# A change to a kernel

A Trainium2 kernel in raw Bass. Each change is traced through the code before it is run; then its result is given, and at the end why.

## The inputs

From the reference program:

~~~python
kernel_name = 'mk_cond_seq_d4_seqx_r4_5c7849'
~~~

The reference program's inputs, by name, type and shape:

~~~text
x: float32 [16, 256, 256]
cond_1024: float32 [16, 256]
mask_BxSxSx11_ik0: int32 [16, 256, 256, 11]
L0_cond_Wm: float32 [256, 1536]
L0_cond_bm: float32 [1536]
L0_cond_Lam_re: float32 [64]
L0_cond_Lam_im: float32 [64]
L0_cond_B_re: float32 [64, 256]
L0_cond_B_im: float32 [64, 256]
L0_cond_C_re: float32 [256, 64]
L0_cond_C_im: float32 [256, 64]
L0_cond_D_diag: float32 [256]
L0_cond_log_step: float32 [64]
L0_cond_Wc: float32 [256, 512]
L0_cond_bc: float32 [512]
L0_cond_W1: float32 [256, 1024]
L0_cond_b1: float32 [1024]
L0_cond_W2: float32 [1024, 256]
L0_cond_b2: float32 [256]
L1_cond_W_self: float32 [256, 512]
L1_cond_b_self: float32 [256]
L1_cond_w_bias: float32 [11]
L1_cond_b_bias: float32 []
L1_cond_Wq: float32 [2, 256, 256]
L1_cond_bq: float32 [2, 256]
L1_cond_Wk: float32 [2, 256, 256]
L1_cond_bk: float32 [2, 256]
L1_cond_Wout: float32 [2, 16, 16, 256]
L1_cond_bout: float32 [2, 256]
L2_cond_ada_w: float32 [256, 1536]
L2_cond_ada_b: float32 [1536]
L2_cond_ssm_w1: float32 [256, 256]
L2_cond_ssm_b1: float32 [256]
L2_cond_ssm_w2: float32 [256, 256]
L2_cond_ssm_b2: float32 [256]
L2_cond_ff_w1: float32 [256, 512]
L2_cond_ff_b1: float32 [512]
L2_cond_ff_w2: float32 [512, 256]
L2_cond_ff_b2: float32 [256]
L3_cond_norm1_w: float32 [256]
L3_cond_film1_w: float32 [256, 512]
L3_cond_film1_b: float32 [512]
L3_cond_q_w: float32 [256, 256]
L3_cond_q_b: float32 [256]
L3_cond_k_w: float32 [256, 256]
L3_cond_k_b: float32 [256]
L3_cond_v_w: float32 [256, 256]
L3_cond_v_b: float32 [256]
L3_cond_proj_w: float32 [256, 256]
L3_cond_proj_b: float32 [256]
L3_cond_norm2_w: float32 [256]
L3_cond_film2_w: float32 [256, 512]
L3_cond_film2_b: float32 [512]
L3_cond_mlp_w1: float32 [256, 1024]
L3_cond_mlp_b1: float32 [1024]
L3_cond_mlp_w2: float32 [1024, 256]
L3_cond_mlp_b2: float32 [256]
~~~

## The kernel

This version passes the check below. Parts that the changes do not touch are left out, as marked.

~~~python
from contextlib import ExitStack
import numpy as np
import concourse.bass as bass
from concourse import mybir
ALU = mybir.AluOpType
ACT = mybir.ActivationFunctionType
AX = mybir.AxisListType
F32 = mybir.dt.float32
BF16 = mybir.dt.bfloat16
I32 = mybir.dt.int32
P = 128
B = 16
NTOK = 256
T = NTOK // P
D = 256
K = D // P
STATES = 64
HEADS, DH, NONGT, LABELS = 16, 16, 20, 11
HPC = 4
CH = HEADS // HPC
HPK = P // DH
# ... lines 22 to 32 left out
NMOD = K * len(MOD)
NMOD0, NMOD2, NMOD3 = K * len(MOD0), K * len(MOD2), K * len(MOD3)
# ... lines 35 to 44 left out
BIASED = ["ff0", "ssm", "ff2"]
GATES = ["s5", "ff0", "ssm", "ff2"]
MLPS = {
    "ff0": (1024, ACT.Gelu_apprx_tanh, "layer", 1e-5),
    "ssm": (256, ACT.Gelu, "layer", 1e-6),
    "ff2": (512, ACT.Gelu_apprx_tanh, "layer", 1e-6),
    "ff3": (1024, ACT.Gelu, "rms", 1e-6),
}
# ... lines 53 to 59 stand in the diff
        def sb(name, shape, dt=F32):
            return ctx.enter_context(nc.sbuf_tensor(name, shape, dt))
        def sem(name):
            return ctx.enter_context(nc.semaphore(name))
        PS = [ctx.enter_context(nc.psum_tensor(f"bank{i}", [P, 512], F32)) for i in range(8)]
        X = sb("X", [P, B * T, D])
# ... lines 66 to 70 left out
        mod = sb("mod", [P, NMOD, B])
# ... lines 72 to 74 left out
        ident = sb("ident", [P, P])
        ident_b = sb("ident_b", [P, P], BF16)
# ... lines 77 to 79 left out
        wmod23 = arena[:, K * NMOD0 * P:].rearrange("p (k n) -> p k n", k=K)
        s5_inT = sb("s5_inT", [P, 2, K, P])
        s5_out = sb("s5_out", [P, 2, D])
        s5_diag = sb("s5_diag", [P, K, P])
# ... lines 84 to 89 left out
        W1 = {n: sb(f"{n}_w1", [P, K, MLPS[n][0]]) for n in MLPS}
        W2 = {n: sb(f"{n}_w2", [P, MLPS[n][0] // P, D]) for n in MLPS}
# ... lines 92 to 104 left out
        hT = sb("hT", [P, 2, K, NTOK])
# ... lines 106 to 110 left out
        s5_in = exT[:, 0, :, :]
# ... lines 112 to 115 left out
        gate_rows = W2["ff3"][0:B, :, :].rearrange("b (g a) d -> b g a d", a=2)
# ... lines 117 to 119 left out
        zc = gT[:, :, 4, :]
        zs = gT[:, :, 5, :]
# ... lines 122 to 145 left out
        nz = sb("nz", [P, 2, T], BF16)
# ... lines 147 to 161 left out
        L = {n: sem(f"loaded_{n}") for n in ("small", "x0", "x", "wmod0", "s5", "wmod23", "w_gat", "w_att")}
        LW = {n: sem(f"loaded_{n}") for n in MLPS}
        consts_done = sem("consts_done")
# ... lines 165 to 170 left out
        s5_in_ready = sem("s5_in_ready")
        s5_inT_psum = sem("s5_inT_psum")
        s5_ready = sem("s5_ready")
        mod23_psum = sem("mod23_psum")
        gates0_ready = sem("gates0_ready")
        gates2_ready = sem("gates2_ready")
# ... lines 177 to 179 left out
        S = {}
# ... lines 181 to 198 left out
        s5 = {k: sem(f"s5_{k}") for k in
                                ("bu_psum", "bu_ready", "rot_ready", "scan_ready", "zs_ready", "zc_ready")}
        ga = {k: sem(f"gat_{k}") for k in
                                ("adj_used", "adj_w", "lab", "cnt", "pen", "cb", "xs_ready", "nz_ready", "nz_psum",
                                 "sf_psum", "sfA_ready", "sfT_ready", "kvrep_ready", "q_psum", "q_ready", "k_psum",
                                 "KB_ready", "v_psum", "VB_ready", "s_psum", "s_biased", "smax_done", "s_shifted",
                                 "exp_done", "ssum_done", "srec_done", "w_ready", "wT_psum", "wT_ready", "bias_done")}
# ... lines 206 to 213 left out
        def wait_x(eng, n, b):
            if n == "s5":
                if isinstance(b, int) and b < 2:
                    eng.wait_ge(L["x0"], 16)
                else:
                    eng.wait_ge(L["x"], 16 * (B // 2 - 1))
# ... lines 220 to 235 left out
        def after(b, lag):
            return not isinstance(b, int) or b >= lag
        def before_end(b, ahead):
            return not isinstance(b, int) or b + ahead < B
        @block.sync
        def _(sp):
            def load(dst, src, s):
                sp.dma_start(dst, src).then_inc(s, 16)
            load(cols[:, :], A["cols"], L["small"])
            load(cond[:, :, :], A["cond"], L["small"])
            load(rows[:, :], A["rows"].partition_broadcast(P), L["small"])
# ... lines 247 to 262 stand in the diff
            def load_gate(n, g):
                def one(b, par):
# ... lines 265 to 267 left out
                    sp.dma_start(gates[:, par, :, :].rearrange("p a d -> p (a d)"),
                                 src.broadcast_to([P, 2 * D])).then_inc(gate_loaded[par], 16)
                steps(sp, one)
            sp.wait_ge(gates0_ready, 1)
            sp.dma_start(gate_dram[:, 0:4 * D], gate_rows[:, 0:2, :, :].rearrange("b g a d -> b (g a d)"))\
# ... lines 273 to 275 left out
            sp.wait_ge(gates2_ready, 1)
# ... lines 277 to 292 left out
            sp.wait_ge(S["ff0"]["x_ready"], B)
# ... lines 294 to 297 left out
            def store(b, par):
                sp.wait_ge(S["ff3"]["x_ready"], b + 1)
                if isinstance(b, int):
                    sp.dma_start(ov[:, 2 * b:2 * b + 2, :], X[:, 2 * b:2 * b + 2, :]).then_inc(stored, 16)
                else:
                    sp.dma_start(ov[:, bass.ds(b * 2, 2), :], X[:, bass.ds(b * 2, 2), :]).then_inc(stored, 16)
# ... lines 304 to 306 left out
        def _(pool):
            pool.memset(ident[:, :], 0.0).then_inc(const_step, 1)
            pool.memset(ident_b[:, :], 0.0).then_inc(const_step, 1)
# ... lines 310 to 321 left out
            pool.affine_select(out=head_mask[:, :, :], in_=head_mask[:, :, :], compare_op=ALU.is_ge, fill=0.0,
                               base=DH - 1, pattern=[[DH, HPK], [0, NONGT]], channel_multiplier=-1)\
                .then_inc(consts_done, 1)
            pool.affine_select(out=v_mask[:, :, :], in_=v_mask[:, :, :], compare_op=ALU.is_ge, fill=0.0,
                               base=NONGT - 1, pattern=[[NONGT, HPC], [0, DH]], channel_multiplier=-1)\
                .then_inc(consts_done, 1)
# ... lines 328 to 332 left out
            def add_bias(n, b, par):
                pool.wait_ge(S[n]["out_read"], b + 1)
                pool.tensor_tensor(upd[:, par, :, :], upd[:, par, :, :],
                                   gates[:, par, 1:2, :].broadcast_to([P, T, D]), ALU.add).then_inc(S[n]["upd_ready"], 1)
            def s5_step(b, par):
                pool.wait_ge(s5["bu_ready"], 2 * (b + 1))
# ... lines 339 to 341 left out
                if after(b, 2):
                    pool.wait_ge(S["s5"]["out_psum"], b - 1)
                pool.tensor_tensor(zc[:, par, :], zst[:, par, :], cosT[:, :], ALU.mult).then_inc(s5["zc_ready"], 1)
            def begin(n):
                if n in NORMS:
                    inv_std(n, 0, 0)
                    inv_std(n, 1, 1)
# ... lines 349 to 380 left out
        def _(act):
            act.wait_ge(L["small"], 16 * 5)
# ... lines 383 to 389 left out
            def modulate(n, b, par):
                s, j = S[n], NORMED.index(n)
# ... lines 392 to 398 stand in the diff
                        .then_inc(s["hT_ready"], 1)
            def hidden(n, b, par):
                s, (H, fn, _, _) = S[n], MLPS[n]
                banks = H // P // 2
                if after(b, 2):
                    act.wait_ge(s["out_psum"], b - 1)
                for j in range(banks):
                    act.wait_ge(s["hid_psum"], b * banks + (j + 1))
                    bank = PS[2 + hid_bank(banks, par, j)]
                    for i in range(2):
                        m = 2 * j + i
                        act.activation(gT[:, par, m, :], bank[:, i * NTOK:(i + 1) * NTOK], fn,
                                       bias=col(f"{n}_b1", m)).then_inc(s["hid_ready"], 1)
            def gat_copy(b, par):
                wait_x(act, "gat", b)
                if not after(b, 2):
                    act.wait_ge(prev("gat")["xT_psum"], B)
                if after(b, 2):
                    act.wait_ge(S["gat"]["xT_psum"], b - 1)
                    act.wait_ge(ga["nz_ready"], b - 1)
                for t in range(T):
                    act.activation(xn[:, par, t, :], X[:, bass.ds(b * 2 + t, 1), :].rearrange("p o d -> p (o d)"),
                                   ACT.Copy, accum_out=rsum[:, par, t:t + 1]).then_inc(ga["xs_ready"], 1)
            def gat_xT(b, par):
                act.wait_ge(S["gat"]["xT_psum"], b + 1)
                if after(b, 2):
                    act.wait_ge(ga["sf_psum"], b - 1)
                act.activation(hT[:, par, :, :].rearrange("p k n -> p (k n)"), PS[0][:, :], ACT.Copy)\
                    .then_inc(S["gat"]["hT_ready"], 1)
            def gat_self(b, par):
                act.wait_ge(ga["sf_psum"], b + 1)
                if after(b, 1):
                    act.wait_ge(ga["sfT_ready"], K * b)
                for k in range(K):
                    act.activation(sfA[:, k, :], PS[2][:, k * NTOK:(k + 1) * NTOK], ACT.Identity,
                                   bias=col("b_self", k)).then_inc(ga["sfA_ready"], 1)
            def gat_q(b, par):
                if after(b, 2):
                    act.wait_ge(ga["s_psum"], T * (b - 1))
                for d in range(2):
                    act.wait_ge(ga["q_psum"], 2 * b + (d + 1))
                    for k in range(K):
                        act.activation(QT[par][:, d, k, :], PS[3 - d][:, k * NTOK:(k + 1) * NTOK], ACT.Identity,
                                       bias=col("bq", 2 * d + k)).then_inc(ga["q_ready"], 1)
# ... lines 443 to 447 left out
            def gat_wT(b, par, t):
                if after(b, 1) and t == 0:
                    act.wait_ge(S["gat"]["out_psum"], b)
                for d in range(2):
                    act.wait_ge(ga["wT_psum"], 4 * b + (2 * t + d + 1))
                    act.activation(wT[0:HPC * NONGT, t, d, :], PS[7 - 7 * d][0:HPC * NONGT, :], ACT.Copy)\
                        .then_inc(ga["wT_ready"], 1)
            def att_qk(b, par):
                for m, (ready, psum, dst, bank, bias) in enumerate(
                        ((at["q_ready"], at["q_psum"], qT, PS[2], "q_b"), (at["k_ready"], at["k_psum"], kT, PS[3], "k_b"))):
                    act.wait_ge(psum, b + 1)
                    if after(b, 2) and m == 0:
                        act.wait_ge(at["s_psum"], b - 1)
                    for k in range(K):
                        act.activation(dst[:, par, k, :], bank[:, k * NTOK:(k + 1) * NTOK], ACT.Identity,
                                       bias=col(bias, k)).then_inc(ready, 1)
# ... lines 464 to 472 left out
            def begin(n):
                if n == "s5":
                    act.wait_ge(mod0_ready, 1)
                    modulate(n, 0, 0)
                if n == "gat":
                    act.wait_ge(mod23_psum, 2)
                    gat_copy(0, 0)
                    gat_copy(1, 1)
# ... lines 481 to 486 stand in the diff
                    att_qk(0, 0)
                def one(b, par):
                    if n == "s5" and before_end(b, 1):
                        modulate(n, b + 1, 1 - par)
                    if n in MLPS:
# ... lines 492 to 506 stand in the diff
                        att_exp(b, par)
                        if before_end(b, 1):
                            att_qk(b + 1, 1 - par)
                steps(act, one)
                if follow:
                    begin(follow)
            begin("s5")
# ... lines 514 to 516 left out
        def _(pe):
            def group(dst, pairs, inc=None):
                for i, (l, r) in enumerate(pairs):
# ... lines 520 to 525 stand in the diff
                group(PS[2][:, j * B:(j + 1) * B],
                      [(wmod0[:, k, j * P:(j + 1) * P], cond[:, k, :]) for k in range(K)])
            for g, name in enumerate(("gate_a", "gate_ff")):
# ... lines 529 to 548 stand in the diff
                    if n == "att" and after(b, 2):
                        pe.wait_ge(at["exT_ready"], b - 1)
                    if prev(n) is S["gat"] and not after(b, 1):
                        pe.wait_ge(ga["wT_ready"], 4 * B)
                for k in range(K):
                    for t in range(T):
# ... lines 555 to 568 stand in the diff
                elif n != "s5":
                    pe.wait_ge(prev(n)["out_read"], B)
                return PS[6 + par]
            def s5_in_mm(b, par):
                s = S["s5"]
# ... lines 574 to 597 stand in the diff
                pe.wait_ge(s["hT_ready"], K * (b + 1))
                for j in range(banks):
# ... lines 600 to 603 left out
                    for i in range(2):
                        m = 2 * j + i
                        group(PS[2 + hid_bank(banks, par, j)][:, i * NTOK:(i + 1) * NTOK],
                              [(W1[n][:, k, m * P:(m + 1) * P], hT[:, par, k, :]) for k in range(K)],
                              s["hid_psum"] if i else None)
            def down(n, b, par):
                s, H = S[n], MLPS[n][0]
                M = H // P
                bank = out_bank(n, b, par)
# ... lines 613 to 618 left out
            def gat_self(b, par):
                pe.wait_ge(S["gat"]["hT_ready"], b + 1)
                if after(b, 1):
                    pe.wait_ge(ga["q_ready"], 4 * b)
                for m in range(K):
                    group(PS[2][:, m * NTOK:(m + 1) * NTOK],
                          [(w_gat[:, k, m * P:(m + 1) * P], hT[:, par, k, :]) for k in range(K)],
                          ga["sf_psum"] if m == K - 1 else None)
            def gat_q(b, par, d):
                pe.wait_ge(ga["sfT_ready"], K * (b + 1))
                if d == 0 and after(b, 1):
                    pe.wait_ge(ga["VB_ready"], b)
                for m in range(K):
                    a = (1 + d) * D + m * P
                    group(PS[3 - d][:, m * NTOK:(m + 1) * NTOK],
                          [(w_gat[:, k, a:a + P], sfT[par][:, k, :]) for k in range(K)],
                          ga["q_psum"] if m == K - 1 else None)
            def gat_k(b, par):
                for d in range(2):
                    for m in range(K):
                        g = 2 * d + m
                        a = (3 + d) * D + m * P
                        group(PS[1][:, 256 + g * NONGT:256 + (g + 1) * NONGT],
                              [(w_gat[:, k, a:a + P], sfT[par][:, k, 0:NONGT]) for k in range(K)],
                              ga["k_psum"] if g == 3 else None)
            def gat_v(b, par):
                pe.wait_ge(ga["kvrep_ready"], b + 1)
                pe.wait_ge(ga["q_ready"], 4 * b + 2)
                group(PS[3][0:HPC * NONGT, :],
                      [(kvrep[:, k, :, :].rearrange("p h m -> p (h m)"), w_gat[:, k, 5 * D:7 * D]) for k in range(K)],
                      ga["v_psum"])
            def gat_scores(b, par, t):
                if t == 0:
                    pe.wait_ge(ga["KB_ready"], 4 * (b + 1))
# ... lines 653 to 657 left out
                for d in range(2):
                    for k in range(K):
                        mm = pe.matmul(PS[4 + d][:, k * HPK * NONGT:(k + 1) * HPK * NONGT],
# ... lines 661 to 663 left out
                mm.then_inc(ga["s_psum"], 1)
            def gat_wT(b, par, t):
                pe.wait_ge(ga["w_ready"], T * b + (t + 1))
                for d in range(2):
                    bank = PS[7 - 7 * d]
                    if t:
                        pe.wait_ge(ga["wT_ready"], 4 * b + (2 * t + d - 1))
                    elif not d:
                        if after(b, 1):
# ... lines 673 to 678 stand in the diff
                                          prb[t][:, h0:h0 + HPC, :].rearrange("p h m -> p (h m)"), ident[:, :])
                    tr.then_inc(ga["wT_psum"], 1)
            def gat_out(b, par):
                if after(b, 1):
                    pe.wait_ge(S["gat"]["out_read"], b)
                else:
                    pe.wait_ge(prev("gat")["out_read"], B)
                pe.wait_ge(ga["VB_ready"], b + 1)
                for t in range(T):
                    pe.wait_ge(ga["wT_ready"], 4 * b + (2 * t + 2))
                    for k in range(K):
                        pe.matmul(PS[6][:, t * D + k * P:t * D + (k + 1) * P], sfT[par][:, k, t * P:(t + 1) * P],
                                  ident[:, :], start=(k == 0), stop=False, skip_group_check=True)
                    for d in range(2):
                        for c in range(CH):
                            mm = pe.matmul(PS[6][:, t * D + c * HPC * DH:t * D + (c + 1) * HPC * DH],
                                           wT[0:HPC * NONGT, t, d, c * P:(c + 1) * P],
# ... lines 696 to 702 stand in the diff
                        pe.wait_ge(ready, K * b)
                    for m in range(K):
                        a = i * D + m * P
# ... lines 706 to 711 stand in the diff
                    pe.wait_ge(ws_ready, 2)
                for t in range(T):
                    group(PS[5][:, t * D:(t + 1) * D],
                          [(hT[:, par, k, t * P:(t + 1) * P], w_vp[:, k, :]) for k in range(K)],
                          at["v_psum"] if t == T - 1 else None)
# ... lines 717 to 725 left out
            def att_exT(b, par):
                pe.wait_ge(at["exp_done"], T * (b + 1))
                for m in range(T):
                    for t in range(T):
                        tr = pe.transpose(PS[par][:, m * NTOK + t * P:m * NTOK + (t + 1) * P],
                                          ex[:, par, t, m * P:(m + 1) * P], ident[:, :])
                tr.then_inc(at["exT_psum"], 1)
            def att_out(b, par):
                bank = out_bank("att", b, par)
                pe.wait_ge(at["v_ready"], b + 1)
                pe.wait_ge(at["exT_ready"], b + 1)
                for t in range(T):
                    group(bank[:, t * D:(t + 1) * D],
                          [(exT[:, par, m, t * P:(t + 1) * P], vp[:, par, m, :]) for m in range(T)],
# ... lines 740 to 761 stand in the diff
                           for k in range(K)])
                group(PS[5][:, 0:D], [(col("v_b", k).broadcast_to([P, P]), w_att[:, k, 3 * D:4 * D]) for k in range(K)],
                      ws_psum)
            def begin(n):
                transposes(n, 0, 0)
            def phase(n, follow):
                if n == "s5":
                    pe.wait_ge(s5_ready, 1)
                if n in MLPS:
                    pe.wait_ge(LW[n], 32)
# ... lines 772 to 784 stand in the diff
                            s5_in_mm(b, par)
                        else:
# ... lines 787 to 818 stand in the diff
                    begin(follow)
                last = (B - 1) % 2
                if n == "s5":
                    s5_out_mm(B - 1, last)
                elif n in MLPS:
                    down(n, B - 1, last)
                elif n == "gat":
                    gat_out(B - 1, last)
                else:
                    att_out(B - 1, last)
# ... lines 829 to 836 stand in the diff
            def link(ins):
                chain[0] += 1
                ins.then_inc(setup_step, 1)
                dve.wait_ge(setup_step, chain[0])
# ... lines 841 to 848 left out
            def s5_scalars():
                dve.wait_ge(L["small"], 16 * 5)
# ... lines 851 to 861 left out
            def s5_setup():
# ... lines 863 to 879 left out
                dve.wait_ge(L["s5"], 16)
                link(ts(s5_tmp[:, 0, :], s5_bc[:, 0, :], c(20)))
                link(ts(s5_tmp[:, 1, :], s5_bc[:, 0, :], c(23)))
                stt(s5_in[:, 0, :], s5_bc[:, 1, :], c(24), s5_tmp[:, 0, :], ALU.mult, ALU.add).then_inc(s5_in_ready, 1)
                stt(s5_in[:, 1, :], s5_bc[:, 1, :], c(25), s5_tmp[:, 1, :], ALU.mult, ALU.add).then_inc(s5_in_ready, 1)
                link(ts(s5_out[:, 0, :], s5_bc[:, 2, :], c(26)))
                link(ts(s5_out[:, 1, :], s5_bc[:, 3, :], -2.0))
                dve.wait_ge(consts_done, 2)
# ... lines 888 to 907 left out
                dve.wait_ge(s5_inT_psum, 1)
                dve.tensor_copy(s5_inT[:, :, :, :].rearrange("p i k n -> p (i k n)"), PS[4][:, :])\
                   .then_inc(s5_ready, 1)
# ... lines 911 to 931 left out
                link(dve.reciprocal(sig[:, :, :], sig[:, :, :]))
                dve.tensor_tensor(cond_silu[:, :, :], cond[:, :, :], sig[:, :, :], ALU.mult).then_inc(silu_ready, 1)
# ... lines 934 to 944 stand in the diff
                v = lambda name: mod[:, MOD[name]:MOD[name] + K, :]
                for name, sc_, sh in (("ssm", "scale_msa", "shift_msa"), ("ff2", "scale_mlp", "shift_mlp")):
# ... lines 947 to 949 left out
                for name, w, sc_, sh in (("att", "norm1_w", "film1_scale", "film1_shift"),
                                         ("ff3", "norm2_w", "film2_scale", "film2_shift")):
                    j, a = NORMED.index(name), COLS[w][0]
                    link(stt(MS[:, j, :, :], v(sc_), 1.0, cols[:, a:a + K].unsqueeze(2).broadcast_to([P, K, B]),
# ... lines 954 to 959 stand in the diff
            def statistics(n, b, par):
                s, (kind, eps) = S[n], NORMS[n]
                wait_x(dve, n, b)
                for t in range(T):
                    dve.bn_stats(stats[:, par, t, :], X[:, bass.ds(b * 2 + t, 1), :].rearrange("p o d -> p (o d)"))\
# ... lines 965 to 996 left out
            def modulate(n, b, par):
# ... lines 998 to 1004 left out
                for k in range(K):
                    ts(hT[:, par, k, :], PS[par][:, k * NTOK:(k + 1) * NTOK], MS[:, j, k, bass.ds(b, 1)],
                       MH[:, j, k, bass.ds(b, 1)], ALU.mult, ALU.add).then_inc(s["hT_ready"], 1)
            def gate(n, b, par):
                s = S[n]
                dve.wait_ge(s["out_psum"], b + 1)
# ... lines 1011 to 1023 left out
            def s5_rotate(b, par):
# ... lines 1025 to 1027 left out
                for i, table in enumerate((cosT, sinT)):
                    dve.tensor_tensor(bu[:, par, i, :], PS[2 + par][:, i * NTOK:(i + 1) * NTOK], table[:, :],
                                      ALU.mult).then_inc(s5["bu_ready"], 1)
            def s5_scan(b, par):
                dve.wait_ge(s5["rot_ready"], b + 1)
                if after(b, 2):
                    dve.wait_ge(s5["zc_ready"], b - 1)
                    dve.wait_ge(S["s5"]["out_psum"], b - 1)
# ... lines 1036 to 1038 left out
                dve.tensor_tensor(zs[:, par, :], zst[:, par, :], sinT[:, :], ALU.mult).then_inc(s5["zs_ready"], 1)
            def gat_nz(b, par):
                dve.wait_ge(ga["xs_ready"], T * (b + 1))
                if after(b, 2):
                    dve.wait_ge(ga["nz_psum"], b - 1)
                ts(nz[:, par, :], rsum[:, par, :], 0.0, None, ALU.not_equal).then_inc(ga["nz_ready"], 1)
            def gat_labels(b, par):
# ... lines 1046 to 1048 left out
                dve.tensor_reduce(cnt, adj[par], AX.X, ALU.add).then_inc(ga["adj_used"], 1)
                dve.wait_ge(ga["adj_w"], b + 1)
                dve.tensor_reduce(lab, adj_w, AX.X, ALU.add).then_inc(ga["lab"], 1)
# ... lines 1052 to 1057 left out
            def gat_sfT(b, par):
                dve.wait_ge(ga["sfA_ready"], K * (b + 1))
                dve.wait_ge(ga["nz_psum"], b + 1)
                if after(b, 2):
                    dve.wait_ge(S["gat"]["out_psum"], b - 1)
# ... lines 1063 to 1070 left out
            def gat_KB(b, par):
                dve.wait_ge(ga["k_psum"], b + 1)
                if after(b, 2):
                    dve.wait_ge(ga["s_psum"], T * (b - 1))
                for g in range(4):
                    stt(KB[par][:, g, :, :],
                        PS[1][:, 256 + g * NONGT:256 + (g + 1) * NONGT].unsqueeze(1).broadcast_to([P, HPK, NONGT]),
                        col("bk", g), head_mask[:, :, :], ALU.add, ALU.mult).then_inc(ga["KB_ready"], 1)
            def gat_VB(b, par):
                dve.wait_ge(ga["v_psum"], b + 1)
                if after(b, 2):
                    dve.wait_ge(S["gat"]["out_psum"], b - 1)
                M = HPC * NONGT
                dve.tensor_tensor(VB[par].rearrange("p d (c n) -> p (d c) n", c=CH),
                                  PS[3][0:M, :].rearrange("p (g n) -> p g n", n=HPC * DH),
                                  v_mask[:, :, :].rearrange("p h e -> p (h e)").unsqueeze(1)
                                  .broadcast_to([M, 2 * CH, HPC * DH]), ALU.mult).then_inc(ga["VB_ready"], 1)
            def gat_bias(b, par, t):
# ... lines 1089 to 1099 left out
                dve.tensor_reduce(smax[t], sco[t], AX.X, ALU.max).then_inc(ga["smax_done"], 1)
            def gat_sum(b, par, t):
                dve.wait_ge(ga["exp_done"], T * b + (t + 1))
                dve.tensor_reduce(ssum[t], prb[t], AX.X, ALU.add).then_inc(ga["ssum_done"], 1)
                dve.wait_ge(ga["ssum_done"], T * b + (t + 1))
                dve.reciprocal(srec[t], ssum[t]).then_inc(ga["srec_done"], 1)
            def gat_residual(b, par):
                dve.wait_ge(S["gat"]["out_psum"], b + 1)
                o = PS[6][:, :].rearrange("p (t d) -> p t d", t=T)
                dve.tensor_tensor(upd[:, par, :, :], o, bout[:, :].unsqueeze(1).broadcast_to([P, T, D]), ALU.add)\
                   .then_inc(S["gat"]["out_read"], 1)
                dve.wait_ge(S["gat"]["out_read"], b + 1)
                xb = X[:, bass.ds(b * 2, 2), :]
                stt(xb, upd[:, par, :, :], 0.0, xb, ALU.max, ALU.add).then_inc(S["gat"]["x_ready"], 1)
            def att_max(b, par):
                dve.wait_ge(at["s_psum"], b + 1)
                dve.tensor_reduce(amax[:, par, :], PS[4][:, :].rearrange("p (t m) -> p t m", t=T), AX.X, ALU.max)\
                   .then_inc(at["amax_done"], 1)
                dve.wait_ge(at["amax_done"], b + 1)
                if after(b, 2):
                    dve.wait_ge(at["exp_done"], T * (b - 1))
                ts(nmax[:, par, :], amax[:, par, :], -(D ** -0.5)).then_inc(at["nmax_done"], 1)
            def att_v(b, par):
                dve.wait_ge(at["v_psum"], b + 1)
                if after(b, 2):
                    dve.wait_ge(S["att"]["out_psum"], b - 1)
                dve.tensor_copy(vp[:, par, :, :].rearrange("p t d -> p (t d)"), PS[5][:, :]).then_inc(at["v_ready"], 1)
            def att_exT(b, par):
                dve.wait_ge(at["exT_psum"], b + 1)
                if after(b, 2):
                    dve.wait_ge(S["att"]["out_psum"], b - 1)
                dve.tensor_copy(exT[:, par, :, :].rearrange("p m n -> p (m n)"), PS[par][:, :])\
                   .then_inc(at["exT_ready"], 1)
                dve.wait_ge(at["exp_done"], T * (b + 1))
                dve.reciprocal(arec[:, par, :], asum[:, par, :]).then_inc(at["arec_done"], 1)
            def att_residual(b, par):
# ... lines 1136 to 1138 left out
                dve.wait_ge(S["att"]["out_psum"], b + 1)
# ... lines 1140 to 1144 left out
                ins.then_inc(S["att"]["out_read"], 1)
            def begin(n):
                if n in NORMS:
                    for b in range(2):
                        statistics(n, b, b)
                        normalise(n, b, b)
                    if n != "s5":
                        modulate(n, 0, 0)
                if n == "gat":
                    gat_nz(0, 0)
                    gat_nz(1, 1)
            def phase(n, follow):
                if n == "gat":
                    gat_labels(0, 0)
# ... lines 1159 to 1164 stand in the diff
                    more = before_end(b, 1)
                    if n in NORMS and before_end(b, 2):
# ... lines 1167 to 1169 left out
                    if n == "s5":
                        s5_rotate(b, par)
# ... lines 1172 to 1207 stand in the diff
                last = (B - 1) % 2
                if n in ("s5", *MLPS):
# ... lines 1210 to 1212 left out
                elif n == "gat":
                    gat_residual(B - 1, last)
                else:
                    att_residual(B - 1, last)
# ... lines 1217 to 1230 stand in the diff
    def tiles(w):
        return np.ascontiguousarray(w.reshape(-1, P, w.shape[1]).transpose(1, 0, 2))
# ... lines 1233 to 1238 left out
    a["wmod23"] = tiles(np.concatenate([g["L2_cond_ada_w"], g["L3_cond_film1_w"], g["L3_cond_film2_w"]], 1))
# ... lines 1240 to 1288 left out
~~~

## The check

Each version is built for the chip and then run in the instruction-level simulator with its race detector on. The run must end, and the outputs must be finite and agree with the reference within bounds. A version can fail by a data race, a semaphore race, a deadlock, NaN or inf, wrong values, a read of memory that it has not written, or a refusal by the build. The simulator fills memory that was never written with NaN and refuses most reads of bytes that still belong to an earlier tile.

## Change 1, to the kernel above

~~~diff
--- before.py
+++ after.py
@@ -53,7 +53,7 @@
 NORMS = {"s5": ("layer", 1e-5), "att": ("rms", 1e-6), **{n: v[2:] for n, v in MLPS.items()}}
 ORDER = ["s5", "ff0", "gat", "ssm", "ff2", "att", "ff3"]
 NORMED = [n for n in ORDER if n in NORMS]
-FIRST, TURNS = 4, 5
+FIRST, TURNS = 3, 5
 LAST = FIRST + 2 * TURNS
 def build_program(nc, A, out):
     with ExitStack() as ctx:
@@ -247,16 +247,17 @@
             load(ff3_w1[:, 0:4 * D], A["gate_bias"].partition_broadcast(B), L["small"])
             load(ff3_w1[:, 4 * D:7 * D], A["out_bias"].partition_broadcast(B), L["small"])
             load(s5_bc[:, :, :], A["s5_bc"], L["s5"])
+            xv = A["x"].rearrange("b (t p) d -> p (b t) d", p=P)
+            load(X[:, 0:4, :], xv[:, 0:4, :], L["x0"])
             load(wmod0, A["wmod0"], L["wmod0"])
-            xv = A["x"].rearrange("b (t p) d -> p (b t) d", p=P)
-            for c in range(B // 2):
-                load(X[:, 4 * c:4 * c + 4, :], xv[:, 4 * c:4 * c + 4, :], L["x" if c else "x0"])
+            for c in range(1, B // 2):
+                load(X[:, 4 * c:4 * c + 4, :], xv[:, 4 * c:4 * c + 4, :], L["x"])
             load(wmod23, A["wmod23"], L["wmod23"])
-            load(W1["ff0"][:, :, :], A["ff0_w1"], LW["ff0"])
-            load(W2["ff0"][:, :, :], A["ff0_w2"], LW["ff0"])
             load(w_gat[:, :, :], A["w_gat"], L["w_gat"])
             load(w_qpart[:, :, :], A["w_qpart"], L["w_gat"])
             load(w_att[:, :, :], A["w_att"], L["w_att"])
+            load(W1["ff0"][:, :, :], A["ff0_w1"], LW["ff0"])
+            load(W2["ff0"][:, :, :], A["ff0_w2"], LW["ff0"])
             for n in ("ssm", "ff2"):
                 load(W1[n][:, :, :], A[f"{n}_w1"], LW[n])
                 load(W2[n][:, :, :], A[f"{n}_w2"], LW[n])
@@ -392,7 +393,6 @@
                 act.wait_ge(s["xT_psum"], b + 1)
                 if after(b, 2):
                     act.wait_ge(s5["bu_psum"], b - 1)
-                    act.wait_ge(s["out_psum"], b - 1)
                 for k in range(K):
                     act.activation(hT[:, par, k, :], PS[par][:, k * NTOK:(k + 1) * NTOK], ACT.Identity,
                                    bias=MH[:, j, k, bass.ds(b, 1)], scale=MS[:, j, k, bass.ds(b, 1)])\
@@ -481,6 +481,8 @@
                     gat_xT(0, 0)
             def phase(n, follow):
                 if n == "gat":
+                    gat_xT(1, 1)
+                    gat_copy(2, 0)
                     gat_self(0, 0)
                     gat_q(0, 0)
                 if n == "att":
@@ -492,15 +494,15 @@
                         hidden(n, b, par)
                     if n == "gat":
                         if before_end(b, 1):
-                            gat_xT(b + 1, 1 - par)
+                            gat_self(b + 1, 1 - par)
+                        if before_end(b, 2):
+                            gat_xT(b + 2, par)
                         gat_exp(b, par, 0)
-                        if before_end(b, 1):
-                            gat_self(b + 1, 1 - par)
                         gat_exp(b, par, 1)
                         if before_end(b, 1):
                             gat_q(b + 1, 1 - par)
-                        if before_end(b, 2):
-                            gat_copy(b + 2, par)
+                        if before_end(b, 3):
+                            gat_copy(b + 3, 1 - par)
                         gat_wT(b, par, 0)
                         gat_wT(b, par, 1)
                     if n == "att":
@@ -520,6 +522,13 @@
                     mm = pe.matmul(dst, l, r, start=(i == 0), stop=(i == len(pairs) - 1))
                 if inc is not None:
                     mm.then_inc(inc, 1)
+            pe.wait_ge(s5_in_ready, 2)
+            pe.wait_ge(consts_done, 2)
+            for i in range(2):
+                for k in range(K):
+                    tr = pe.transpose(PS[4][:, (2 * i + k) * P:(2 * i + k + 1) * P], s5_in[:, i, k * P:(k + 1) * P],
+                                      ident[:, :])
+            tr.then_inc(s5_inT_psum, 1)
             pe.wait_ge(L["small"], 16 * 5)
             pe.wait_ge(L["wmod0"], 16)
             for j in range(NMOD0):
@@ -529,20 +538,15 @@
                 a = MOD[name] * P
                 group(PS[3][0:B, g * D:(g + 1) * D], [(cond[:, k, :], wmod0[:, k, a:a + D]) for k in range(K)],
                       mod0_psum if g else None)
-            pe.wait_ge(s5_in_ready, 2)
-            pe.wait_ge(consts_done, 2)
-            for i in range(2):
-                for k in range(K):
-                    tr = pe.transpose(PS[4][:, (2 * i + k) * P:(2 * i + k + 1) * P], s5_in[:, i, k * P:(k + 1) * P],
-                                      ident[:, :])
-            tr.then_inc(s5_inT_psum, 1)
             def transposes(n, b, par):
                 s = S[n]
                 if n == "gat":
                     pe.wait_ge(ga["xs_ready"], T * (b + 1))
                     bank = PS[0]
-                    if after(b, 2):
-                        pe.wait_ge(ga["wT_ready"], 4 * (b - 1))
+                    if after(b, 1):
+                        pe.wait_ge(s["hT_ready"], b)
+                    if after(b, 3):
+                        pe.wait_ge(ga["wT_ready"], 4 * (b - 2))
                 else:
                     pe.wait_ge(xn_ready, T * (nth(n, b) + 1))
                     bank = PS[par]
@@ -555,14 +559,14 @@
                         tr = pe.transpose(bank[:, k * NTOK + t * P:k * NTOK + (t + 1) * P],
                                           xn[:, par, t, k * P:(k + 1) * P], ident[:, :])
                 tr.then_inc(s["xT_psum"], 1)
-                if n == "gat":
-                    pe.wait_ge(ga["nz_ready"], b + 1)
-                    if after(b, 1):
-                        pe.wait_ge(ga["KB_ready"], 4 * b)
-                    for t in range(T):
-                        mm = pe.matmul(PS[1][:, t * P:(t + 1) * P], nz[:, par, t:t + 1].broadcast_to([P, P]),
-                                       ident_b[:, :], start=True, stop=True)
-                    mm.then_inc(ga["nz_psum"], 1)
+            def gat_zero_rows(b, par):
+                pe.wait_ge(ga["nz_ready"], b + 1)
+                if after(b, 1):
+                    pe.wait_ge(ga["KB_ready"], 4 * b)
+                for t in range(T):
+                    mm = pe.matmul(PS[1][:, t * P:(t + 1) * P], nz[:, par, t:t + 1].broadcast_to([P, P]),
+                                   ident_b[:, :], start=True, stop=True)
+                mm.then_inc(ga["nz_psum"], 1)
             def out_bank(n, b, par):
                 if after(b, 2):
                     pe.wait_ge(S[n]["out_read"], b - 1)
@@ -574,24 +578,25 @@
                 pe.wait_ge(s["hT_ready"], K * (b + 1))
                 if after(b, 2):
                     pe.wait_ge(s5["bu_ready"], 2 * (b - 1))
+                bank = out_bank("s5", b, par)
+                for t in range(T):
+                    for k in range(K):
+                        pe.matmul(bank[:, t * D + k * P:t * D + (k + 1) * P], hT[:, par, k, t * P:(t + 1) * P],
+                                  s5_diag[:, k, :], start=(t == 0 and k == 0), stop=False, skip_group_check=True)
                 for i in range(2):
                     group(PS[2 + par][:, i * NTOK:(i + 1) * NTOK],
                           [(s5_inT[:, i, k, :], hT[:, par, k, :]) for k in range(K)], s5["bu_psum"] if i else None)
             def s5_out_mm(b, par):
-                s = S["s5"]
-                bank = out_bank("s5", b, par)
+                bank = PS[6 + par]
                 pe.wait_ge(s5["zc_ready"], b + 1)
                 pe.wait_ge(s5["zs_ready"], b + 1)
                 for t in range(T):
                     tok = slice(t * P, (t + 1) * P)
-                    pe.matmul(bank[:, t * D:(t + 1) * D], zc[:, par, tok], s5_out[:, 0, :], start=True, stop=False,
+                    pe.matmul(bank[:, t * D:(t + 1) * D], zc[:, par, tok], s5_out[:, 0, :], start=False, stop=False,
                               skip_group_check=True)
-                    pe.matmul(bank[:, t * D:(t + 1) * D], zs[:, par, tok], s5_out[:, 1, :], start=False, stop=False,
-                              skip_group_check=True)
-                    for k in range(K):
-                        mm = pe.matmul(bank[:, t * D + k * P:t * D + (k + 1) * P], hT[:, par, k, tok],
-                                       s5_diag[:, k, :], start=False, stop=True, skip_group_check=True)
-                mm.then_inc(s["out_psum"], 1)
+                    mm = pe.matmul(bank[:, t * D:(t + 1) * D], zs[:, par, tok], s5_out[:, 1, :], start=False,
+                                   stop=True, skip_group_check=True)
+                mm.then_inc(S["s5"]["out_psum"], 1)
             def up(n, b, par):
                 s, H = S[n], MLPS[n][0]
                 banks = H // P // 2
@@ -673,6 +678,8 @@
                             pe.wait_ge(ga["wT_ready"], 4 * b)
                         else:
                             pe.wait_ge(prev("gat")["out_read"], B)
+                    elif before_end(b, 2):
+                        pe.wait_ge(S["gat"]["hT_ready"], b + 3)
                     for c in range(CH):
                         h0 = (d * HEADS + c * HPC)
                         tr = pe.transpose(bank[0:HPC * NONGT, c * P:(c + 1) * P],
@@ -696,7 +703,7 @@
                                            VB[par][:, d, c * HPC * DH:(c + 1) * HPC * DH],
                                            start=False, stop=(d == 1), skip_group_check=True)
                 mm.then_inc(S["gat"]["out_psum"], 1)
-            def att_qkv(b, par):
+            def att_qk(b, par):
                 pe.wait_ge(S["att"]["hT_ready"], K * (b + 1))
                 for i, (psum, ready, bank) in enumerate(((at["q_psum"], at["q_ready"], PS[2]), (at["k_psum"], at["k_ready"], PS[3]))):
                     if after(b, 1):
@@ -706,6 +713,7 @@
                         group(bank[:, m * NTOK:(m + 1) * NTOK],
                               [(w_att[:, k, a:a + P], hT[:, par, k, :]) for k in range(K)],
                               psum if m == K - 1 else None)
+            def att_v(b, par):
                 if after(b, 1):
                     pe.wait_ge(at["v_ready"], b)
                 else:
@@ -740,22 +748,24 @@
                           S["att"]["out_psum"] if t == T - 1 else None)
             def setup23():
                 pe.wait_ge(L["wmod23"], 16)
-                pe.wait_ge(s5["bu_ready"], 2 * B)
                 pe.wait_ge(silu_ready, 3)
+                pe.wait_ge(s5_ready, 1)
                 for j in range(NMOD2 + NMOD3):
                     c = cond_silu if j < NMOD2 else cond
-                    group(PS[2][:, j * B:(j + 1) * B], [(wmod23[:, k, j * P:(j + 1) * P], c[:, k, :]) for k in range(K)])
+                    group(PS[4][:, j * B:(j + 1) * B], [(wmod23[:, k, j * P:(j + 1) * P], c[:, k, :]) for k in range(K)])
                 pe.wait_ge(L["w_gat"], 32)
                 for m in range(K):
                     a = NMOD2 + NMOD3 + m
-                    group(PS[2][:, a * B:(a + 1) * B],
+                    group(PS[4][:, a * B:(a + 1) * B],
                           [(w_qpart[:, k, m * P:(m + 1) * P], cond[:, k, :]) for k in range(K)],
                           mod23_psum if m == K - 1 else None)
                 for g, name in enumerate(("gate_msa", "gate_mlp")):
                     a = (MOD[name] - NMOD0) * P
-                    group(PS[3][0:B, g * D:(g + 1) * D],
+                    group(PS[5][0:B, g * D:(g + 1) * D],
                           [(cond_silu[:, k, :], wmod23[:, k, a:a + D]) for k in range(K)], mod23_psum if g else None)
+            def setup_vp():
                 pe.wait_ge(L["w_att"], 16)
+                pe.wait_ge(gates2_ready, 1)
                 for m in range(K):
                     group(PS[4][:, m * D:(m + 1) * D],
                           [(w_att[:, k, 2 * D + m * P:2 * D + (m + 1) * P], w_att[:, k, 3 * D:4 * D])
@@ -772,13 +782,16 @@
                 if n == "ff0":
                     pe.wait_ge(ws_ready, 2)
                 if n == "gat":
+                    transposes(n, 1, 1)
+                    gat_zero_rows(0, 0)
                     gat_self(0, 0)
                     gat_q(0, 0, 0)
                     gat_q(0, 0, 1)
                     gat_k(0, 0)
                     gat_v(0, 0)
                 if n == "att":
-                    att_qkv(0, 0)
+                    att_qk(0, 0)
+                    att_v(0, 0)
                 def one(b, par):
                     if n == "s5" or n in MLPS:
                         if n == "s5":
@@ -787,32 +800,40 @@
                             up(n, b, par)
                         if before_end(b, 1):
                             transposes(n, b + 1, 1 - par)
+                        if n == "s5" and isinstance(b, int) and b == LAST:
+                            setup23()
+                        if n == "s5" and isinstance(b, int) and b == LAST + 1:
+                            setup_vp()
                         if after(b, 1):
                             (s5_out_mm if n == "s5" else lambda *a: down(n, *a))(b - 1, 1 - par)
                     more = before_end(b, 1)
                     if n == "gat":
+                        if more:
+                            gat_zero_rows(b + 1, 1 - par)
+                            gat_self(b + 1, 1 - par)
+                        if after(b, 1):
+                            gat_out(b - 1, 1 - par)
                         gat_scores(b, par, 0)
+                        if before_end(b, 2):
+                            transposes(n, b + 2, par)
+                        gat_scores(b, par, 1)
+                        if more:
+                            gat_q(b + 1, 1 - par, 0)
+                            gat_q(b + 1, 1 - par, 1)
+                            gat_k(b + 1, 1 - par)
+                        gat_wT(b, par, 0)
+                        if more:
+                            gat_v(b + 1, 1 - par)
+                        gat_wT(b, par, 1)
+                    if n == "att":
                         if more:
                             transposes(n, b + 1, 1 - par)
-                        gat_scores(b, par, 1)
-                        if more:
-                            gat_self(b + 1, 1 - par)
-                            gat_q(b + 1, 1 - par, 0)
-                            gat_q(b + 1, 1 - par, 1)
-                        gat_wT(b, par, 0)
-                        if more:
-                            gat_k(b + 1, 1 - par)
-                            gat_v(b + 1, 1 - par)
-                        gat_wT(b, par, 1)
-                        if more:
-                            gat_out(b, par)
-                    if n == "att":
                         att_scores(b, par)
                         if more:
-                            transposes(n, b + 1, 1 - par)
-                            att_qkv(b + 1, 1 - par)
+                            att_qk(b + 1, 1 - par)
                         att_exT(b, par)
                         if more:
+                            att_v(b + 1, 1 - par)
                             att_out(b, par)
                 steps(pe, one)
                 if follow:
@@ -829,8 +850,6 @@
             begin("s5")
             for n, follow in zip(ORDER, ORDER[1:] + [None]):
                 phase(n, follow)
-                if n == "s5":
-                    setup23()
         @block.vector
         def _(dve):
             chain = [0]
@@ -934,11 +953,11 @@
             def mods23():
                 dve.wait_ge(mod23_psum, 2)
                 a, n23 = COLS["mod"][0] + NMOD0, NMOD2 + NMOD3
-                link(dve.tensor_tensor(mod[:, NMOD0:, :], PS[2][:, 0:n23 * B].rearrange("p (j b) -> p j b", b=B),
+                link(dve.tensor_tensor(mod[:, NMOD0:, :], PS[4][:, 0:n23 * B].rearrange("p (j b) -> p j b", b=B),
                                        cols[:, a:a + n23].unsqueeze(2).broadcast_to([P, n23, B]), ALU.add))
                 link(dve.tensor_copy(qpart[:, :, :],
-                                     PS[2][:, n23 * B:(n23 + K) * B].rearrange("p (j b) -> p j b", b=B)))
-                link(dve.tensor_tensor(gate_rows[:, 2:4, 0, :], PS[3][0:B, :].rearrange("b (g d) -> b g d", g=2),
+                                     PS[4][:, n23 * B:(n23 + K) * B].rearrange("p (j b) -> p j b", b=B)))
+                link(dve.tensor_tensor(gate_rows[:, 2:4, 0, :], PS[5][0:B, :].rearrange("b (g d) -> b g d", g=2),
                                        gate_bias[:, 2:4, :], ALU.add))
                 dve.tensor_tensor(gate_rows[:, 2:4, 1, :], gate_rows[:, 2:4, 0, :], out_bias[:, 1:3, :], ALU.mult)\
                    .then_inc(gates2_ready, 1)
@@ -954,6 +973,7 @@
                              ALU.add, ALU.mult))
                     link(dve.tensor_copy(MH[:, j, :, :], v(sh)))
                 link(dve.tensor_tensor(bout[:, :], row("bout0"), row("bout1"), ALU.add))
+            def vp_weights():
                 dve.wait_ge(ws_psum, 1)
                 dve.tensor_copy(w_vp[:, :, :], PS[4][:, :].rearrange("p (k n) -> p k n", k=K)).then_inc(ws_ready, 1)
                 dve.tensor_tensor(att_row[:, :], PS[5][:, 0:D], row("proj_b"), ALU.add).then_inc(ws_ready, 1)
@@ -1159,6 +1179,7 @@
                     gat_sfT(0, 0)
                     gat_KB(0, 0)
                     gat_VB(0, 0)
+                    gat_nz(2, 0)
                 if n == "att":
                     att_v(0, 0)
                 def one(b, par):
@@ -1172,36 +1193,40 @@
                     if n in MLPS and more:
                         modulate(n, b + 1, 1 - par)
                     if n == "att":
-                        att_max(b, par)
                         if more:
                             modulate(n, b + 1, 1 - par)
+                        att_max(b, par)
+                        att_exT(b, par)
+                        if more:
+                            att_v(b + 1, 1 - par)
                     if n in NORMS and before_end(b, 2):
                         normalise(n, b + 2, par)
                     if n == "s5":
                         s5_scan(b, par)
+                        if isinstance(b, int) and b == LAST:
+                            mods23()
+                        if isinstance(b, int) and b == LAST + 1:
+                            vp_weights()
                     if n in ("s5", *MLPS) and after(b, 1):
                         gate(n, b - 1, 1 - par)
                     if n == "gat":
                         gat_bias(b, par, 0)
-                        gat_bias(b, par, 1)
                         if more:
                             gat_sfT(b + 1, 1 - par)
+                        gat_bias(b, par, 1)
+                        if after(b, 1):
+                            gat_residual(b - 1, 1 - par)
                         gat_sum(b, par, 0)
+                        if more:
+                            gat_KB(b + 1, 1 - par)
                         gat_sum(b, par, 1)
                         if more:
                             gat_labels(b + 1, 1 - par)
-                        if before_end(b, 2):
-                            gat_nz(b + 2, par)
-                        if more:
-                            gat_KB(b + 1, 1 - par)
                             gat_VB(b + 1, 1 - par)
-                            gat_residual(b, par)
-                    if n == "att":
-                        if more:
-                            att_v(b + 1, 1 - par)
-                        att_exT(b, par)
-                        if more:
-                            att_residual(b, par)
+                        if before_end(b, 3):
+                            gat_nz(b + 3, 1 - par)
+                    if n == "att" and more:
+                        att_residual(b, par)
                 steps(dve, one)
                 if follow:
                     begin(follow)
@@ -1217,14 +1242,12 @@
             s5_scalars()
             link(dve.memset(sign[0:STATES, :], 1.0))
             link(dve.memset(sign[STATES:P, :], -1.0))
+            s5_setup()
             mods0()
+            begin("s5")
             silu()
-            begin("s5")
-            s5_setup()
             for n, follow in zip(ORDER, ORDER[1:] + [None]):
                 phase(n, follow)
-                if n == "s5":
-                    mods23()
 _OUT = ((B, NTOK, D), "float32")
 def lay_out(inputs):
     g = {k: np.asarray(v) for k, v in inputs.items()}
~~~

### Trace

1. Hunks in order.
- `FIRST` 4 to 3, so `LAST` 14 to 13.
- SP: x0 is loaded before wmod0, and the ff0 weights after w_att.
- ACT s5 `modulate` loses its `out_psum` wait.
- ACT gat: `gat_xT(1)` and `gat_copy(2)` as prologue, then xT two ahead and copy three ahead.
- PE: the s5_in transposes (PS[4]) move to the top.
- PE `transposes` for gat gains `hT_ready`, and its wT wait becomes `4*(b-2)`. `gat_zero_rows` (PS[1]) is split out.
- PE s5: the diag matmuls move into `s5_in_mm` (PS[6+par]).
- PE `gat_wT` gains an `hT_ready` wait; `att_qkv` is split.
- `setup23` goes to PS[4]/PS[5] inside step 13, `setup_vp` into step 14.
- PE gat and att loops are reordered. DVE: `vp_weights` is split off, loops are reordered, and `s5_setup` precedes `mods0`.

2. Trip counts. Integers 0..2, symbolic 3..12, integers 13..15. `before_end` is True for symbolic b; 12+3=15 is below 16, so `gat_copy(b+3)` stays in range. `after(b, 3)` is True for symbolic b, whose least value is 3. The body of `steps`, with its parity handling, is left out; the verdict does not guess at it.

3. Does ACT `modulate` overwrite hT too early? The old `out_psum` wait guarded the diag reads in `s5_out_mm`. Those reads now precede the bu groups in `s5_in_mm`, whose last matmul increments `bu_psum`. The remaining `act.wait_ge(s5["bu_psum"], b - 1)` covers them, since the Trainium skill (TensorE) states that matmuls complete in program order. Closed.

4. Accumulation in PS[6+par]. `start=(t == 0 and k == 0)` clears the bank's bits and writes columns 0..127. The other three diag writes meet clear bits and overwrite; zc and zs then add with start False. The PSUM page of the Trainium skill gives this rule: bits clear over the whole bank, then overwrite or add per column. Between `s5_in_mm(b)` and `s5_out_mm(b)`, PE touches the other parity's bank, PS[0..3] and PS[4]/PS[5]. `out_bank` waits `out_read >= b-1`; at b=2 that is gate(0), which DVE runs in step 1 after `s5_out_mm(0)` in PE step 1. No cycle and correct sums.

5. Startup. PE first needs `s5_in_ready` 2 and `consts_done` 2; DVE now runs `s5_setup` before `mods0`, so PE's transposes come before `mod0_psum` is needed. No circle. Formerly `s5_ready` implied that `mods0` had finished with PS[2]/PS[3]. Is that lost for `s5_in_mm(1)`, which writes PS[3]? It needs `hT_ready`, hence the transposes of `xn`, hence statistics that DVE issues in `begin("s5")` after `mods0`; VectorE is strict FIFO. Still ordered. The `s5_diag` write sits in left-out lines of `s5_setup`, which also precedes that begin.

6. setup23 in step 13. PS[4] was last read by the s5_inT copy, closed by `pe.wait_ge(s5_ready, 1)`; PS[5] has no printed s5 user. `mods23` waits `mod23_psum` 2. DVE reaches it after `s5_scan(13)`, which needs `out_psum` 12, that is `s5_out_mm(11)` in PE step 12. PE reaches setup23 after `transposes(14)`, whose input `normalise(14)` is DVE step 12. `setup_vp` rewrites PS[4]/PS[5] only after `gates2_ready`, on the op following the linked reads. `vp_weights` waits `ws_psum`. `w_vp`'s declaration is left out, so an alias cannot be judged.

7. gat, PS[0]. It holds xT and the d=1 transposes of w.
- `transposes(1)`: `hT_ready >= 1`, so xT(0) is read.
- `transposes(2)` in step 0: `hT_ready >= 2`; no wT exists yet.
- `transposes(3)` in step 1: `wT_ready >= 4`, all of wT(0).
- `gat_wT(0,t=0,d=1)`: `hT_ready >= 3`, so xT(2) is read.
- Step 7: `transposes(9)` waits wT 28, wT(0..6); then wT(7) waits `hT_ready` 10.
- Step 14 has no `transposes(16)`; the d=0 wait `wT_ready >= 56` covers the preceding reader.
All PS[0] turns are ordered.

8. gat, PS[1]/[2]/[3]. `gat_zero_rows(b+1)` waits `KB_ready 4*(b+1)`, which follows sfT(b) on DVE. `gat_k(b+1)` follows `gat_q`, which waits `sfT_ready K*(b+2)`. `gat_self(b+1)` writes PS[2] after `q_ready 4*(b+1)`. `gat_q` d=0 waits `VB_ready b+1`, and `gat_v` waits `q_ready 4*(b+1)+2`. Every reader named here is covered.

9. gat deadlock, step b.
- ACT: self(b+1), xT(b+2), exp 0 and 1, q(b+1), copy(b+3), wT.
- PE: zero, self, out(b-1), scores 0, transposes(b+2), scores 1, q, k, wT 0, v, wT 1.
- DVE: bias 0, sfT(b+1), bias 1, residual(b-1), sum 0, KB, sum 1, labels, VB, nz(b+3).
sfT(b+1) needs `nz_psum b+2`, sfA and `out_psum b`, all issued earlier. `transposes(b+2)` needs copy(b+2), from ACT step b-1 or the prologue. KB(b+1) needs `gat_k`, ahead of wT 0. wT 0 needs sum 0; VB needs `gat_v`, which needs wT 0 and q. ACT q follows exp 1, which needs bias 1 and so scores 1. Nothing points backward. In step 0 copy(2) needs `xT_psum` 1 and `nz_ready` 1, both from begin. The waits in the exp and bias helpers are left out.

10. gat buffers. copy(b+3) reuses slot 1-par: `xT_psum >= b+2` and `nz_ready >= b+2` mean that trip b+1's xn and rsum are consumed. nz(b+3) waits `nz_psum b+2`. sfT and VB for b+1 wait `out_psum b`, so out(b-1) has read its slot. ACT's wT waits `out_psum b`, satisfied earlier on PE. Step 15 performs out(14) and residual(14); the unchanged tails do 15. Counts reach 16.

11. att. `transposes(b+1)` goes to PS[1-par], where exT(b-1) lay; `exT_ready >= b` guards it. DVE `modulate(b+1)` now precedes `att_max(b)`, matching PE. `att_v(b+1)` on PE waits `v_ready b+1`; DVE's copy waits `out_psum b`, and then comes `att_out(b)`. For b=0, `att_v` keeps `ws_ready`. No cycle.

12. The loads only change order; x0 still counts 16 and x counts 7 times 16. The riskiest new access is the shared PS[0] in gat, closed by `pe.wait_ge(S["gat"]["hT_ready"], b + 3)` with `4 * (b - 2)`. Remaining doubt rests on left-out lines (parity in `steps`, the aliasing of `w_vp`). The forecast is a pass.

Verdict before the run: it passes the check (chance of passing: 77 in 100).

### Result

The version passed the check.

## Why change 1 passed

A near version failed with a data race:

~~~text
PsumBankConflict: PSUM bank conflict (core 0): PE WRITE(bank0) and the earlier Activation READ(bank0) both use PSUM bank 0, partitions 0-31, and nothing orders them: the earlier instruction is Activation instruction #170 and engine PE is only synchronized with Activation instructions through #169.
Prior Instruction I-967 : ACT Activation wait:S[gat_xT_psum]>=1 out=[dt.float32@hT_set:[[1024, 128], [1, 512]]] in=[dt.float32@bank0_set:[[512, 128], [1, 512]], 0, 1, 0] func=ActivationFunctionType.Copy  update:S[gat_hT_ready]++1
[cut]
~~~

From that version to this one:

~~~diff
--- before.py
+++ after.py
@@ -544,4 +544,6 @@
                     pe.wait_ge(ga["xs_ready"], T * (b + 1))
                     bank = PS[0]
+                    if after(b, 1):
+                        pe.wait_ge(s["hT_ready"], b)
                     if after(b, 3):
                         pe.wait_ge(ga["wT_ready"], 4 * (b - 2))
~~~

The easiest place to break is bank 0 in gat: `transposes` writes it for every trip with `bank = PS[0]`, and ACT reads it back in `gat_xT`. Trip 1's transposes now run in PE's prologue.

There `xs_ready` at 4 shows only that `gat_copy(1, 1)` has finished, and ACT issues that before `gat_xT(0, 0)`. The added `pe.wait_ge(s["hT_ready"], b)`, with b = 1, waits for the increment that `gat_xT(0, 0)` itself makes.

The near version lacks exactly that line. Its message names the earlier access: an Activation read of bank 0 that waits `gat_xT_psum` >= 1 and raises `gat_hT_ready`, hence `gat_xT(0, 0)`, #170. PE was synchronized only through #169, likely the last copy of `gat_copy(1, 1)`. The PE write is likely `transposes(n, 1, 1)`.

For later trips `gat_self(b + 1, 1 - par)` already waits for the same `hT_ready` count, b + 2, earlier in PE's step, so the line decides trip 1. Against the w transposes in the bank, `4 * (b - 2)` and `hT_ready` b + 3 order the turns.

The deciding rule, two engines on one bank with nothing ordering them, comes from the message. The Trainium skill's PSUM page states the same by bank and quadrant. On a chip: not run.

The trace in hindsight. The forecast was right. Step 7 decided it: "`transposes(1)`: `hT_ready >= 1`, so xT(0) is read" is the ordering whose removal gave the near version's conflict. No conclusion is false here, but step 9 misplaces copy(2): `gat_copy(2, 0)` runs in ACT's prologue, and step 0 issues copy(3), whose waits on `xT_psum` 2 and `nz_ready` 2 are also met before the loops. Recounted: `transposes(3)` waits 4, `transposes(9)` waits 28, wT(7) waits `hT_ready` 10, and step 14's d=0 wait is 56. Step 12 singled out `b + 3` and `4 * (b - 2)` as closing the risk, while the near run turned on the wait of step 7's first line.

Steps 2, 6 and 9 left open the parity in `steps`, the aliasing of `w_vp` and the waits in the exp and bias helpers; the pass settles these for the simulator. Step 9's "wT 0 needs sum 0" also rests on left-out lines that raise `w_ready`.

To carry over. When a producer into a single PSUM bank is moved ahead into a prologue, check its first trips for a wait that covers the previous reader, such as one on its own increment; a wait on an instruction which that engine issued before the reader does not cover the read.
